# A change to a kernel

A Trainium2 kernel in raw Bass. Each change is traced through the code before it is run; then its result is given, and at the end why.

## The inputs

From the reference program:

~~~python
kernel_name = 'mk_gnn_ffn_d4_gnn_r32_202eb6'
~~~

The reference program's inputs, by name, type and shape:

~~~text
x: float32 [3125, 256]
src: int32 [50000]
dst: int32 [50000]
L0_gnn_W: float32 [256, 256]
L0_gnn_att_src: float32 [4, 64]
L0_gnn_att_dst: float32 [4, 64]
L0_gnn_bias: float32 [256]
L0_ffn_router_w: float32 [8, 256]
L0_ffn_w1: float32 [8, 256, 256]
L0_ffn_b1: float32 [8, 256]
L0_ffn_w2: float32 [8, 256, 256]
L0_ffn_b2: float32 [8, 256]
L1_gnn_W1: float32 [256, 256]
L1_gnn_a1_src: float32 [4, 64]
L1_gnn_a1_dst: float32 [4, 64]
L1_gnn_W2: float32 [256, 256]
L1_gnn_a2_src: float32 [1, 256]
L1_gnn_a2_dst: float32 [1, 256]
L1_ffn_U_i: float32 [256, 256]
L1_ffn_V_i: float32 [256, 256]
L1_ffn_b_i: float32 [256]
L1_ffn_U_f: float32 [256, 256]
L1_ffn_V_f: float32 [256, 256]
L1_ffn_b_f: float32 [256]
L1_ffn_U_c: float32 [256, 256]
L1_ffn_V_c: float32 [256, 256]
L1_ffn_b_c: float32 [256]
L1_ffn_U_o: float32 [256, 256]
L1_ffn_V_o: float32 [256, 256]
L1_ffn_b_o: float32 [256]
L2_gnn_W1: float32 [256, 256]
L2_gnn_b1: float32 [256]
L2_gnn_W2: float32 [256, 256]
L2_gnn_b2: float32 [256]
L2_gnn_W3: float32 [256, 256]
L2_gnn_b3: float32 [256]
L2_ffn_Wr: float32 [256, 8]
L2_ffn_br: float32 [8]
L2_ffn_ln_g: float32 [8, 256]
L2_ffn_ln_b: float32 [8, 256]
L2_ffn_W1: float32 [8, 256, 1024]
L2_ffn_b1: float32 [8, 1024]
L2_ffn_W2: float32 [8, 1024, 256]
L2_ffn_b2: float32 [8, 256]
L3_gnn_W: float32 [256, 256]
L3_ffn_Wg: float32 [256, 8]
L3_ffn_bg: float32 [8]
L3_ffn_W1: float32 [8, 256, 512]
L3_ffn_b1: float32 [8, 512]
L3_ffn_W2: float32 [8, 512, 256]
L3_ffn_b2: float32 [8, 256]
~~~

## The kernel

This version passes the check below. Parts that the changes do not touch are left out, as marked.

~~~python
import concourse.bass as bass
from concourse import mybir
from contextlib import ExitStack, contextmanager
N, E, D = 3125, 50000, 256
P, T = 125, 25
NN = N * N
HUGE = 1.0e30
CAP = 3.0e38
TOL = 2.0 ** -18
EPS = 1e-5
class Unit:
    def __init__(self, sem):
        self.sem, self.count, self.queue = sem, 0, []
class Program:
    NAMES = ("tensor", "vector", "scalar", "gpsimd", "sync")
    def __init__(self, nc, tag, lanes):
        self.nc = nc
        self.units = {n: Unit(nc.alloc_semaphore(f"{tag}_{n}")) for n in self.NAMES}
        self.lanes = [[nc.alloc_semaphore(f"{tag}_dma{i}"), 0] for i in range(lanes)]
    def add(self, name, fn, waits):
        u = self.units[name]
        u.count += 1
        u.queue.append((fn, [w for w in waits if w is not None], u.sem, 1))
        return (u.sem, u.count)
    def pe(self, fn, *waits):
        return self.add("tensor", fn, waits)
    def ve(self, fn, *waits):
        return self.add("vector", fn, waits)
    def se(self, fn, *waits):
        return self.add("scalar", fn, waits)
    def ge(self, fn, *waits):
        return self.add("gpsimd", fn, waits)
    def dma(self, lane, fn, *waits, by="sync"):
        at = self.lanes[lane]
        at[1] += 16
        self.units[by].queue.append((fn, [w for w in waits if w is not None], at[0], 16))
        return (at[0], at[1])
    def hold(self, name, *waits):
        self.units[name].queue.append((None, [w for w in waits if w is not None], None, 0))
    def flush(self):
        nc = self.nc
        with nc.Block() as block:
            for name in self.NAMES:
                queue, self.units[name].queue = self.units[name].queue, []
                def body(e, queue=queue):
                    passed = {}
                    if not queue:
                        e.nop()
                    for fn, waits, sem, by in queue:
                        for s, v in waits:
                            if passed.get(s.num, 0) < v:
                                e.wait_ge(s, v)
                                passed[s.num] = v
                        if fn is not None:
                            fn(e).then_inc(sem, by)
                block_of(block, name)(body)
    def numbers(self):
        nums = [u.sem.num for u in self.units.values()] + [s.num for s, _ in self.lanes]
        assert max(nums) - min(nums) + 1 == len(nums)
        return range(min(nums), max(nums) + 1)
    def rewind(self):
        for u in self.units.values():
            u.count = 0
        for lane in self.lanes:
            lane[1] = 0
def block_of(block, name):
    return {"tensor": block.tensor, "vector": block.vector, "scalar": block.scalar,
            "gpsimd": block.gpsimd, "sync": block.sync}[name]
class Ring:
    def __init__(self, items):
        self.items, self.free, self.at = list(items), [None] * len(items), -1
    def take(self):
        self.at = (self.at + 1) % len(self.items)
        return self.items[self.at], self.free[self.at], self.at
    def give(self, i, mark):
        self.free[i] = mark
def program(nc, a, upto=99, start=0):
    f32, bf16, i32 = mybir.dt.float32, mybir.dt.bfloat16, mybir.dt.int32
    ALU = mybir.AluOpType
    ACT = mybir.ActivationFunctionType
    AX = mybir.AxisListType
# ... lines 82 to 85 left out
    def sb(ctx, shape, dt=f32):
        names[0] += 1
        return ctx.enter_context(nc.sbuf_tensor(f"sb{names[0]}", shape, dt))
    @contextmanager
    def phase():
        with ExitStack() as ctx:
            yield ctx
            p.flush()
    A1 = nc.dram_tensor("adj", (NN + 128, 1), f32).ap()
    NEG = nc.dram_tensor("neg", (T, P, N), bf16).ap()
    ROWS = [nc.dram_tensor(f"rows{i}", (T * 4, P), f32).ap() for i in range(3)]
    KD = nc.dram_tensor("keys", (P, 400), f32).ap()
    adj = A1[0:NN, :].rearrange("(t p i) o -> t p (i o)", p=P, i=N)
    with top:
        PS = top.enter_context(nc.psum_tensor("ps", [128, 8, 512], f32))
        X = sb(top, [P, T, D])
        ident = sb(top, [128, 128])
# ... lines 103 to 106 left out
        dis1 = sb(top, [P, T])
        def bank(i, n=512, rows=128):
            return PS[0:rows, i, 0:n]
        def layernorm(ctx, src, dst, *waits):
            st = sb(ctx, [P, T, 6])
            mv = sb(ctx, [P, T, 2])
            rs = sb(ctx, [P, T, 2])
            for t in range(T):
                m = p.ve(lambda e, t=t: e.bn_stats(st[:, t, :], src[:, t, :]), *waits)
            for t in range(T):
                m = p.ve(lambda e, t=t: e.bn_aggr(mv[:, t, :], st[:, t, :]), m)
# ... lines 118 to 125 left out
        def evacuate(out, src, mark):
            turn[0] += 1
            if turn[0] % 2:
                return p.se(lambda e: e.activation(out, src, ACT.Copy), mark)
            return p.ve(lambda e: e.tensor_copy(out, src), mark)
        def transposed(src, dst, marks, banks):
            out = []
            for g in range(7):
                ts = range(4 * g, min(4 * g + 4, T))
                both = []
                for h in range(2):
                    b, free, i = banks.take()
                    def go(e, ts=ts, h=h, b=b):
                        for n, t in enumerate(ts):
                            r = e.transpose(PS[:, b, n * P:n * P + P],
                                            src[:, t, h * 128:h * 128 + 128], ident[0:P, 0:P])
                        return r
                    m = p.pe(go, free, marks[ts[-1]])
                    n = len(ts) * P
                    m = evacuate(dst[:, h, 500 * g:500 * g + n], bank(b, n), m)
                    banks.give(i, m)
                    both.append(m)
                out.append(both)
            return out
        def rows_gemm(XT, W, marks, banks, sink, *waits):
            for t0 in range(0, T, 2):
                ts = range(t0, min(t0 + 2, T))
                b, free, i = banks.take()
                def go(e, ts=ts, b=b):
                    for n, t in enumerate(ts):
                        for k in range(2):
                            r = e.matmul(PS[0:P, b, n * D:n * D + D], XT[:, k, t * P:t * P + P],
                                         W[:, k, :], start=k == 0, stop=k == 1)
                    return r
                m = p.pe(go, free, *marks[ts[-1] // 4], *marks[ts[0] // 4], *waits)
                banks.give(i, sink(b, ts, m))
        def small_gemm(XT, W, n, marks, b, free, *waits):
            def go(e):
                for t in range(T):
                    for k in range(2):
                        r = e.matmul(PS[0:P, b, t * n:t * n + n], XT[:, k, t * P:t * P + P],
                                     W[:, k, :], start=k == 0, stop=k == 1)
                return r
            return p.pe(go, free, *[m for ms in marks for m in ms], *waits)
        def broadcast_row(ap, parts):
            return ap.unsqueeze(0).broadcast_to([parts, ap.shape[0]])
# ... lines 172 to 178 left out
        def edges(ctx):
            C, G = 400, 40
            se_, de = sb(ctx, [P, C], i32), sb(ctx, [P, C], i32)
            key = sb(ctx, [P, C])
            R = sb(ctx, [P, P, G])
            Q = sb(ctx, [P, G, P])
# ... lines 185 to 232 left out
        with phase() as ctx:
# ... lines 234 to 239 left out
            for bk in range(T):
# ... lines 241 to 244 left out
                for g in range(7):
                    js = range(4 * g, min(4 * g + 4, T))
                    b, bfree, bi = banks.take()
                    def go(e, js=js, b=b, tile=tile):
                        for n, j in enumerate(js):
                            r = e.transpose(PS[0:P, b, n * P:n * P + P], tile[:, j, :], ident[0:P, 0:P])
                        return r
# ... lines 252 to 272 left out
        def to_rows(ctx, cols, n, ROW, bank_i, lane, *waits):
            k = T * n
            tmp = sb(ctx, [k, P])
            flat = cols.rearrange("p t n -> p (t n)")
            m = p.pe(lambda e: e.transpose(PS[0:k, bank_i, 0:P], flat, ident[0:P, 0:P]), *waits)
            m = p.se(lambda e: e.activation(tmp[:, :], PS[0:k, bank_i, 0:P], ACT.Copy), m)
            return p.dma(lane, lambda e: e.dma_start(ROW[0:k, :], tmp[:, :]), m)
        def from_row(row, ROW, n, h, lane, *waits):
            src = ROW[0:T * n, :].rearrange("(t n) i -> n t i", n=n)[h]
            return p.dma(lane, lambda e: e.dma_start(
                row[:, :].rearrange("p (t i) -> p t i", i=P),
                src.unsqueeze(0).broadcast_to([P, T, P])), *waits)
        def attention(ctx, H, C, HA, SD, loops, finish):
            M = sb(ctx, [P, T, H])
# ... lines 287 to 289 left out
            sc = sb(ctx, [P, T, H])
            with ExitStack() as c:
                SR = [sb(c, [P, N]) for _ in range(H)]
# ... lines 293 to 316 left out
                m = p.ve(lambda e: e.tensor_tensor(c1[:, :, :], d, M[:, :, :], ALU.subtract), m)
# ... lines 318 to 324 left out
            G = min(H, 2)
            R = [[sb(ctx, [P, N]) for _ in range(2)] for _ in range(G)]
            if C == 64:
                sets = [(range(0, T), 7)]
                cut = 14
            else:
                sets = [(range(0, 7), 1), (range(7, 13), 1), (range(13, 19), 1), (range(19, 25), 1)]
                cut = 7
            work = Ring([sb(ctx, [P, cut * P]) for _ in range(6)])
            ads = Ring([sb(ctx, [P, N if C == 64 else cut * P]) for _ in range(3 if C == 64 else 6)])
            whole = {}
            last = [[None, None] for _ in range(G)]
            ended = [None] * G
            pending = []
            def second(u):
                h, g, j, tiles, part, per, w, wi, ad, ai, ld, first_mark = u
                n, at0 = len(part) * P, (part[0] - tiles[0]) * P
                if loops and j in tiles and ld not in whole:
                    whole[ld] = p.ve(lambda e, at=(j - tiles[0]) * P: e.tensor_tensor(
                        ad[:, at:at + P], ad[:, at:at + P], ident[0:P, 0:P], ALU.add), ld)
                ld = whole.get(ld, ld)
                mk = p.se(lambda e: e.activation(w[:, 0:n], w[:, 0:n], ACT.Exp), first_mark)
                mk = p.ve(lambda e: e.scalar_tensor_tensor(
                    w[:, 0:n], w[:, 0:n], CAP, ad[:, at0:at0 + n], ALU.min, ALU.mult), mk, ld)
                if g == G - 1 and part[-1] == tiles[-1]:
                    ads.give(ai, mk)
                def go(e):
                    for t in part:
                        n = t - tiles[0]
                        b, at = 4 * g + n // per, (n % per) * (C + 1)
                        r = e.matmul(PS[0:P, b, at:at + C + 1], w[:, (t - part[0]) * P:(t - part[0]) * P + P],
                                     HA[:, j, h, :], start=(j == 0 and n % per == 0),
                                     stop=j == T - 1, skip_group_check=True)
                    return r
                mk = p.pe(go, mk, ended[g] if j == 0 else None)
                work.give(wi, mk)
                if j == T - 1 and part[-1] == tiles[-1]:
                    ended[g] = finish(h, tiles, per, 4 * g, mk)
            for h0 in range(0, H, G):
                rows = [[from_row(R[g][r], ROWS[1 + r], H, h0 + g, 12 + 2 * g + r, last[g][r])
                         for r in range(2)] for g in range(G)]
                for tiles, per in sets:
                    lo, n = tiles[0] * P, len(tiles) * P
                    for j in range(T):
                        ad, free, ai = ads.take()
                        ld = p.dma(1 + ai, lambda e, ad=ad, j=j, lo=lo, n=n: e.dma_start(
                            ad[:, 0:n], adj[j][:, lo:lo + n]), free)
                        for g in range(G):
                            h = h0 + g
                            for k in range(0, len(tiles), cut):
                                part = tiles[k:k + cut]
                                w, wfree, wi = work.take()
                                s0, s1 = part[0] * P, (part[-1] + 1) * P
                                last[g][0] = p.se(lambda e, w=w, j=j, h=h, g=g, s0=s0, s1=s1: e.activation(
                                    w[:, 0:s1 - s0], R[g][0][:, s0:s1], ACT.Identity, bias=SD[:, j, h:h + 1]),
                                    rows[g][0], wfree)
                                last[g][1] = p.ve(
                                    lambda e, w=w, j=j, h=h, g=g, s0=s0, s1=s1: e.scalar_tensor_tensor(
                                        w[:, 0:s1 - s0], R[g][1][:, s0:s1], s2[:, j, h:h + 1], w[:, 0:s1 - s0],
                                        ALU.add, ALU.max), rows[g][1], last[g][0])
                                pending.append((h, g, j, tiles, part, per, w, wi, ad, ai, ld, last[g][1]))
                                if len(pending) > 2:
                                    second(pending.pop(0))
            while pending:
                second(pending.pop(0))
        def gat(XTm, banks, ctx, XT, W, WN, AB, H, C, HA, SD):
            w = sb(ctx, [128, 2, D])
            wn = sb(ctx, [128, 2, D])
            ab = sb(ctx, [128, 2, 2 * H])
            wa = sb(ctx, [128, 2, 2 * H])
            l1 = p.dma(1, lambda e: e.dma_start(w[:, :, :], W.rearrange("(k p) n -> p k n", p=128)))
            l2 = p.dma(2, lambda e: e.dma_start(wn[:, :, :], WN.rearrange("(k p) n -> p k n", p=128)))
            l3 = p.dma(3, lambda e: e.dma_start(ab[:, :, :], AB.rearrange("(k p) n -> p k n", p=128)))
            b, free, i = banks.take()
            def go(e):
                for k in range(2):
                    for c in range(2):
                        r = e.matmul(PS[:, b, 64 * k:64 * k + 2 * H], wn[:, c, k * 128:k * 128 + 128],
                                     ab[:, c, :], start=c == 0, stop=c == 1)
                return r
            m = p.pe(go, l2, l3, free)
            for k in range(2):
                m2 = p.ve(lambda e, k=k: e.tensor_copy(wa[:, k, :], PS[:, b, 64 * k:64 * k + 2 * H]), m)
            banks.give(i, m2)
            b2, free, i = banks.take()
            m = small_gemm(XT, wa, 2 * H, XTm, b2, free, m2)
            m = p.ve(lambda e: e.tensor_copy(SD[:, :, :].rearrange("p t n -> p (t n)"),
                                             bank(b2, T * 2 * H, P)), m)
            banks.give(i, m)
            p.ge(lambda e: e.memset(HA[:, :, :, C:C + 1], 1.0))
            def sink(b, ts, m):
                return evacuate(HA[:, ts[0]:ts[-1] + 1, :, 0:C],
                                bank(b, len(ts) * D, P).rearrange("p (t h c) -> p t h c", h=H, c=C), m)
            rows_gemm(XT, w, XTm, banks, sink, l1)
        def numerators(base, n, per, C):
            out = []
            for b in range((n + per - 1) // per):
                k = min(per, n - b * per)
                out.append((b * per, k, PS[0:P, base + b, 0:k * (C + 1)].rearrange("p (t c) -> p t c", c=C + 1)))
            return out
        def normalised(rec, base, tiles, per, C, mark, then):
            for at, k, s in numerators(base, len(tiles), per, C):
                m = p.ve(lambda e, s=s, k=k: e.tensor_scalar(rec[:, 0:k, :], s[:, :, C:C + 1], 1e-16, None,
                                                             ALU.add), mark)
                m = p.ve(lambda e, k=k: e.reciprocal(rec[:, 0:k, :], rec[:, 0:k, :]), m)
                mark = then(tiles[0] + at, k, s[:, :, 0:C], rec[:, 0:k, :].broadcast_to([P, k, C]), m)
            return mark
        if start < 1 <= upto:
            with phase() as ctx:
                HA = sb(ctx, [P, T, 4, 65])
                SD = sb(ctx, [P, T, 8])
                with ExitStack() as c:
                    XN = sb(c, [P, T, D])
                    XT = sb(c, [128, 2, N])
# ... lines 439 to 449 left out
                def finish(h, tiles, per, base, mark):
                    def then(t0, k, s, r, m):
                        m = p.ve(lambda e: e.tensor_tensor(o[:, 0:k, :], s, r, ALU.mult), m)
                        end.append(m)
                        m = p.ve(lambda e: e.tensor_tensor(
                            o[:, 0:k, :], o[:, 0:k, :],
                            bias[:, 64 * h:64 * h + 64].unsqueeze(1).broadcast_to([P, k, 64]), ALU.add), m, bl)
                        m = p.ve(lambda e: e.tensor_scalar(o2[:, 0:k, :], o[:, 0:k, :], 0.0, None, ALU.min), m)
                        m = p.se(lambda e: e.activation(o2[:, 0:k, :], o2[:, 0:k, :], ACT.Exp), m)
                        m = p.ve(lambda e: e.scalar_tensor_tensor(o[:, 0:k, :], o[:, 0:k, :], 0.0,
                                                                  o2[:, 0:k, :], ALU.max, ALU.add), m)
                        x = X[:, t0:t0 + k, 64 * h:64 * h + 64]
                        return p.ve(lambda e: e.scalar_tensor_tensor(x, o[:, 0:k, :], -1.0, x,
                                                                     ALU.add, ALU.add), m)
                    end = []
                    normalised(rec, base, tiles, per, 64, mark, then)
                    return end[-1]
                attention(ctx, 4, 64, HA, SD, True, finish)
        def routing(ctx, XT, xm, Wr, bias, norm, banks):
            wr = sb(ctx, [128, 2, 8])
            L = sb(ctx, [P, T, 8])
            R = sb(ctx, [P, T, 8])
            O1, O2, K = sb(ctx, [P, T, 8]), sb(ctx, [P, T, 8]), sb(ctx, [P, T, 8])
            io = sb(ctx, [P, 8])
            s1 = sb(ctx, [P, T, 1])
            l1 = p.dma(14, lambda e: e.dma_start(wr[:, :, :], Wr.rearrange("(k p) n -> p k n", p=128)))
            i0 = p.ge(lambda e: e.iota(io[:, :], [[1, 8]], base=0, channel_multiplier=0,
                                       allow_small_or_imprecise_dtypes=True))
            b, free, i = banks.take()
            m = small_gemm(XT, wr, 8, xm, b, free, l1)
            lv = PS[0:P, b, 0:8 * T].rearrange("p (t n) -> p t n", n=8)
            if bias is not None:
                br = sb(ctx, [P, 8])
                l2 = p.dma(15, lambda e: e.dma_start(br[:, :], broadcast_row(bias, P)))
                m = p.ve(lambda e: e.tensor_tensor(L[:, :, :], lv, br[:, :].unsqueeze(1).broadcast_to([P, T, 8]),
                                                   ALU.add), m, l2)
            else:
                m = p.ve(lambda e: e.tensor_copy(L[:, :, :], lv), m)
            banks.give(i, m)
            sx = s1[:, :, :].broadcast_to([P, T, 8])
            iob = io[:, :].unsqueeze(1).broadcast_to([P, T, 8])
            def red(src, op, m):
                return p.ve(lambda e: e.tensor_reduce(s1[:, :, 0], src[:, :, :], AX.X, op), m)
            def tt(out, x, y, op, m, *w):
                return p.ve(lambda e: e.tensor_tensor(out[:, :, :], x[:, :, :] if x is not None else None, y, op),
                            m, *w)
            if norm is not None:
                m = red(L, ALU.max, m)
                m = tt(L, L, sx, ALU.subtract, m)
                m = p.se(lambda e: e.activation(L[:, :, :], L[:, :, :], ACT.Exp), m)
                m = red(L, ALU.add, m)
                m = p.ve(lambda e: e.reciprocal(s1[:, :, :], s1[:, :, :]), m)
                m = tt(L, L, sx, ALU.mult, m)
            def first(src, out, m):
                m = red(src, ALU.max, m)
                m = tt(K, src, sx, ALU.is_equal, m)
                m = p.ve(lambda e: e.scalar_tensor_tensor(K[:, :, :], K[:, :, :], -8.0, iob, ALU.mult, ALU.add),
                         m, i0)
                m = red(K, ALU.min, m)
                return tt(out, K, sx, ALU.is_equal, m)
            m = first(L, O1, m)
            m = p.ve(lambda e: e.scalar_tensor_tensor(R[:, :, :], O1[:, :, :], -HUGE, L[:, :, :],
                                                      ALU.mult, ALU.add), m)
            m = first(R, O2, m)
            m = tt(O1, O1, O2[:, :, :], ALU.add, m)
            if norm is not None:
                m = tt(O1, O1, L[:, :, :], ALU.mult, m)
                m = red(O1, ALU.add, m)
                if norm == "probs":
                    m = p.ve(lambda e: e.tensor_scalar(s1[:, :, :], s1[:, :, :], 1e-12, None, ALU.max), m)
                m = p.ve(lambda e: e.reciprocal(s1[:, :, :], s1[:, :, :]), m)
                m = tt(O1, O1, sx, ALU.mult, m)
            return O1, m
        def experts(ctx, XT, xm, Cw, cm, W1, b1, W2, b2, hid, scale, banks1, banks2, xready):
# ... lines 524 to 534 left out
            CT = sb(ctx, [8, N])
            b2s = sb(ctx, [8, D])
            l2 = p.dma(11, lambda e: e.dma_start(b2s[:, :], b2))
            for g in range(7):
                ts = range(4 * g, min(4 * g + 4, T))
                b, free, i = banks1.take()
                def go(e, ts=ts, b=b):
                    for n, t in enumerate(ts):
                        r = e.transpose(PS[0:8, b, n * P:n * P + P], Cw[:, t, :], ident[0:P, 0:P])
                    return r
# ... lines 545 to 549 left out
            for t0 in range(0, T, 2):
                ts = range(t0, min(t0 + 2, T))
                b, free, i = banks2.take()
                def go(e, ts=ts, b=b):
                    for n, t in enumerate(ts):
                        r = e.matmul(PS[0:P, b, n * D:n * D + D], CT[:, t * P:t * P + P], b2s[:, :],
                                     start=True, stop=True)
                    return r
# ... lines 558 to 564 left out
            def load(ex):
                i = ex % 2
                w = used[i]
                loads[ex] = [
                    p.dma(1 + 3 * i, lambda e, i=i, ex=ex: e.dma_start(
                        w1s[i][:, :, :], W1[ex].rearrange("(k p) n -> p k n", p=128)), w),
                    p.dma(2 + 3 * i, lambda e, i=i, ex=ex: e.dma_start(
                        w2s[i][:, :, :], W2[ex].rearrange("(k p) n -> p k n", p=128)), w),
                    p.dma(3 + 3 * i, lambda e, i=i, ex=ex: e.dma_start(b1s[i][:, :], b1[ex]), w)]
            def up(ex, g):
# ... lines 575 to 587 left out
                for c in range(nh):
                    b, free, bi = banks1.take()
                    def go(e, b=b, c=c):
                        for k in range(2):
                            r = e.matmul(bank(b, n), w1s[i][:, k, 128 * c:128 * c + 128], src(k),
                                         start=k == 0, stop=k == 1)
                        return r
# ... lines 595 to 601 left out
            def down(ex, g, ht, hi, ready):
# ... lines 603 to 605 left out
                for t0 in range(0, len(ts), 2):
                    pair = ts[t0:t0 + 2]
                    b, free, bi = banks2.take()
                    def go(e, b=b, pair=pair, t0=t0):
                        for n in range(len(pair)):
                            for c in range(nh):
                                r = e.matmul(PS[0:P, b, n * D:n * D + D],
                                             ht[:, c, (t0 + n) * P:(t0 + n) * P + P],
                                             w2s[i][:, c, :], start=c == 0, stop=c == nh - 1)
                        return r
# ... lines 616 to 639 left out
        if start < 2 <= upto:
            with phase() as ctx:
                XT = sb(ctx, [128, 2, N])
                banks = Ring(range(4))
                with ExitStack() as c:
                    XN = sb(c, [P, T, D])
# ... lines 646 to 653 left out
        if start < 3 <= upto:
            with phase() as ctx:
                H1 = sb(ctx, [P, T, D])
                with ExitStack() as c0:
                    HA = sb(c0, [P, T, 4, 65])
                    SD = sb(c0, [P, T, 8])
                    with ExitStack() as c:
                        XN = sb(c, [P, T, D])
                        XT = sb(c, [128, 2, N])
# ... lines 663 to 668 left out
                    def finish(h, tiles, per, base, mark):
                        def then(t0, k, s, r, m):
                            x = H1[:, t0:t0 + k, 64 * h:64 * h + 64]
                            m = p.ve(lambda e: e.tensor_tensor(x, s, r, ALU.mult), m)
                            end.append(m)
                            return p.ve(lambda e: e.tensor_scalar(x, x, 0.0, None, ALU.max), m)
                        end = []
                        return normalised(rec, base, tiles, per, 64, mark, then)
                    attention(c0, 4, 64, HA, SD, False, finish)
                    p.flush()
                with ExitStack() as c0:
                    HB = sb(c0, [P, T, 1, 257])
                    SD = sb(c0, [P, T, 2])
                    with ExitStack() as c:
                        XT = sb(c, [128, 2, N])
# ... lines 684 to 689 left out
                    def finish2(h, tiles, per, base, mark):
                        def then(t0, k, s, r, m):
                            m = p.ve(lambda e: e.tensor_tensor(o[:, :, :], s, r, ALU.mult), m)
                            x = X[:, t0:t0 + 1, :]
                            return p.ve(lambda e: e.tensor_tensor(x, x, o[:, :, :], ALU.add), m)
                        return normalised(rec, base, tiles, per, 256, mark, then)
                    attention(c0, 1, 256, HB, SD, False, finish2)
                    p.flush()
        if start < 4 <= upto:
            L, NC = 25, 125
            with ExitStack() as ctx:
                XG = sb(ctx, [128, 6, N])
                HS = sb(ctx, [128, 2, N])
                V = sb(ctx, [128, 2, 6, 128])
                with ExitStack() as c:
                    XT = sb(c, [128, 2, N])
                    U = sb(c, [128, 2, 6, 128])
                    bg = sb(c, [128, 6])
                    XN = sb(c, [P, T, D])
# ... lines 709 to 722 left out
                    for g in range(7):
                        n = min(500, N - 500 * g)
                        for m6 in range(6):
                            b, free, i = banks.take()
                            def go(e, b=b, m6=m6, g=g, n=n):
                                for k in range(2):
                                    r = e.matmul(bank(b, n), U[:, k, m6, :], XT[:, k, 500 * g:500 * g + n],
                                                 start=k == 0, stop=k == 1)
                                return r
# ... lines 732 to 751 left out
                with nc.Fori(0, NC):
                    flag = nc.values_load(go_on[0:1, 0:1], min_val=0, max_val=1)
                    nc.all_engine_barrier(sem_only=True)
                    with nc.If(flag == 1):
# ... lines 756 to 758 left out
                        for s in range(L):
# ... lines 760 to 762 left out
                            for b, gates in ((2 * (s % 2), (4, 5)), (2 * (s % 2) + 1, (0, 1, 2, 3))):
                                def go(e, b=b, gates=gates, hprev=hprev):
                                    for n, g6 in enumerate(gates):
                                        for k in range(2):
                                            r = e.matmul(PS[:, b, n * 128:n * 128 + NC], V[:, k, g6, :],
                                                         hprev(k), start=k == 0, stop=k == 1)
                                    return r
# ... lines 770 to 807 left out
                for t0 in range(0, T, 2):
                    ts = range(t0, min(t0 + 2, T))
                    b, free, i = banks.take()
                    def go(e, ts=ts, b=b):
                        for n, t in enumerate(ts):
                            for k in range(2):
                                r = e.transpose(PS[0:P, b, n * D + 128 * k:n * D + 128 * k + 128],
                                                HS[:, k, t * P:t * P + P], ident[:, :])
                        return r
# ... lines 817 to 820 left out
                p.flush()
        def convolution(ctx, banks, XT, xm, W, dis, HS, finish):
            w = sb(ctx, [128, 2, D])
            l1 = p.dma(1, lambda e: e.dma_start(w[:, :, :], W.rearrange("(k p) n -> p k n", p=128)))
            def sink(b, ts, m):
                k = len(ts)
                return p.ve(lambda e: e.tensor_tensor(
                    HS[:, ts[0]:ts[0] + k, :], bank(b, k * D, P).rearrange("p (t d) -> p t d", d=D),
                    dis[:, ts[0]:ts[0] + k].unsqueeze(2).broadcast_to([P, k, D]), ALU.mult), m)
# ... lines 830 to 834 left out
            for tiles in (range(0, half), range(half, T)):
                lo, n = tiles[0] * P, len(tiles) * P
                for j in range(T):
                    ad, free, i = ads.take()
                    ld = p.dma(2 + i, lambda e, ad=ad, j=j, lo=lo, n=n: e.dma_start(
                        ad[:, 0:n], adj[j][:, lo:lo + n]), free)
                    def go(e, ad=ad, j=j, tiles=tiles):
                        for n, t in enumerate(tiles):
                            r = e.matmul(PS[0:P, n // 2, (n % 2) * D:(n % 2) * D + D],
                                         ad[:, n * P:n * P + P], HS[:, j, :],
                                         start=(j == 0 and n % 2 == 0), stop=j == T - 1,
                                         skip_group_check=True)
                        return r
# ... lines 848 to 852 left out
        if start < 5 <= upto:
            with phase() as ctx:
                Y = sb(ctx, [P, T, D])
                XT = sb(ctx, [128, 2, N])
                HS = sb(ctx, [P, T, D])
# ... lines 858 to 860 left out
                for layer in (1, 2, 3):
                    with ExitStack() as c:
# ... lines 863 to 866 left out
                        xm = transposed(Y, XT, [None] * T, banks)
                        def finish(ts, s, m, layer=layer, bias=bias, bl=bl):
                            k = len(ts)
                            y, hs = Y[:, ts[0]:ts[0] + k, :], HS[:, ts[0]:ts[0] + k, :]
                            dd = dis0[:, ts[0]:ts[0] + k].unsqueeze(2).broadcast_to([P, k, D])
                            bb = bias[:, :].unsqueeze(1).broadcast_to([P, k, D])
                            m = end = p.ve(lambda e: e.tensor_tensor(y, s, hs, ALU.add), m)
                            m = p.ve(lambda e: e.tensor_tensor(y, y, dd, ALU.mult), m)
                            m = p.ve(lambda e: e.tensor_tensor(y, y, bb, ALU.add), m, bl)
                            if layer < 3:
                                p.ve(lambda e: e.tensor_scalar(y, y, 0.0, None, ALU.max), m)
                            else:
                                x = X[:, ts[0]:ts[0] + k, :]
                                p.ve(lambda e: e.tensor_tensor(x, x, y, ALU.add), m)
                            return end
                        convolution(c, banks, XT, xm, a[f"L2_gnn_W{layer}"], dis0, HS, finish)
                        p.flush()
        if start < 6 <= upto:
            with phase() as ctx:
                banks = Ring(range(4))
                XT = sb(ctx, [128, 2, N])
                Cw = sb(ctx, [P, T, 8])
                none = [()] * 7
                with ExitStack() as c0:
                    XN = sb(c0, [P, T, D])
# ... lines 892 to 904 left out
        if start < 7 <= upto:
            with phase() as ctx:
                Y = sb(ctx, [P, T, D])
                XT = sb(ctx, [128, 2, N])
                HS = sb(ctx, [P, T, D])
# ... lines 910 to 913 left out
                def finish3(ts, s, m):
                    k = len(ts)
                    dd = dis1[:, ts[0]:ts[0] + k].unsqueeze(2).broadcast_to([P, k, D])
                    x = X[:, ts[0]:ts[0] + k, :]
                    o, free, i = outs.take()
                    m = end = p.ve(lambda e: e.tensor_tensor(o[:, 0:k, :], s, dd, ALU.mult), m, free)
                    outs.give(i, p.ve(lambda e: e.tensor_tensor(x, x, o[:, 0:k, :], ALU.add), m))
                    return end
                convolution(ctx, banks, XT, xm, a["L3_gnn_W"], dis1, HS, finish3)
        if start < 8 <= upto:
            with phase() as ctx:
                XT = sb(ctx, [128, 2, N])
                banks = Ring(range(4))
                with ExitStack() as c:
                    XN = sb(c, [P, T, D])
# ... lines 929 to 967 left out
def kernel(**inputs):
# ... lines 969 to 973 left out
    for name, v in laid_out(inputs).items():
        arrays[f"in_{name}"] = v
        args[name] = nc.dram_tensor(f"in_{name}", v.shape, _mybir.dt.from_np(v.dtype), kind="ExternalInput").ap()
    args["out"] = nc.dram_tensor("out_0", (3125, 256), _mybir.dt.float32, kind="ExternalOutput").ap()
# ... lines 978 to 981 left out
~~~

## The check

Each version is built for the chip and then run in the instruction-level simulator with its race detector on. The run must end, and the outputs must be finite and agree with the reference within bounds. A version can fail by a data race, a semaphore race, a deadlock, NaN or inf, wrong values, a read of memory that it has not written, or a refusal by the build. The simulator fills memory that was never written with NaN and refuses most reads of bytes that still belong to an earlier tile.

## Change 1, to the kernel above

~~~diff
--- before.py
+++ after.py
@@ -123,11 +123,11 @@
                     dst[:, t, :], src[:, t, :], mv[:, t, 0:1], rs[:, t, 1:2], ALU.subtract, ALU.mult), m))
             return marks
         turn = [0]
-        def evacuate(out, src, mark):
+        def evacuate(out, src, *marks):
             turn[0] += 1
             if turn[0] % 2:
-                return p.se(lambda e: e.activation(out, src, ACT.Copy), mark)
-            return p.ve(lambda e: e.tensor_copy(out, src), mark)
+                return p.se(lambda e: e.activation(out, src, ACT.Copy), *marks)
+            return p.ve(lambda e: e.tensor_copy(out, src), *marks)
         def transposed(src, dst, marks, banks):
             out = []
             for g in range(7):
@@ -287,6 +287,7 @@
             c1 = sb(ctx, [P, T, H])
             c2 = sb(ctx, [P, T, H])
             s2 = sb(ctx, [P, T, H])
+            s8 = sb(ctx, [P, T, H])
             sc = sb(ctx, [P, T, H])
             with ExitStack() as c:
                 SR = [sb(c, [P, N]) for _ in range(H)]
@@ -314,7 +315,8 @@
                 m = p.ve(lambda e: e.tensor_tensor(c1[:, :, :], M[:, :, :], d, ALU.add), m)
                 m = p.ve(lambda e: e.scalar_tensor_tensor(M[:, :, :], c1[:, :, :], 0.2, c1[:, :, :],
                                                           ALU.mult, ALU.max), m)
-                m = p.ve(lambda e: e.tensor_tensor(c1[:, :, :], d, M[:, :, :], ALU.subtract), m)
+                m = p.ve(lambda e: e.tensor_scalar(c1[:, :, :], d, 0.8, None, ALU.mult), m)
+                m = p.ve(lambda e: e.tensor_scalar(s8[:, :, :], SD[:, :, 0:H], 0.8, None, ALU.mult), m)
                 m = p.ve(lambda e: e.scalar_tensor_tensor(c2[:, :, :], d, 0.2, M[:, :, :],
                                                           ALU.mult, ALU.subtract), m)
                 p.ve(lambda e: e.tensor_scalar(s2[:, :, :], SD[:, :, 0:H], 0.2, None, ALU.mult), m)
@@ -322,71 +324,122 @@
                 r2 = to_rows(c, c2[:, :, :], H, ROWS[2], 2, 17, m)
                 p.hold("sync", r1, r2)
                 p.flush()
+            wide = C > 128
             G = min(H, 2)
             R = [[sb(ctx, [P, N]) for _ in range(2)] for _ in range(G)]
-            if C == 64:
-                sets = [(range(0, T), 7)]
-                cut = 14
-            else:
-                sets = [(range(0, 7), 1), (range(7, 13), 1), (range(13, 19), 1), (range(19, 25), 1)]
-                cut = 7
-            work = Ring([sb(ctx, [P, cut * P]) for _ in range(6)])
-            ads = Ring([sb(ctx, [P, N if C == 64 else cut * P]) for _ in range(3 if C == 64 else 6)])
+            sets = ([range(0, 7), range(7, 13), range(13, 19), range(19, 25)] if wide else
+                    [range(0, 9), range(9, 17), range(17, 25)])
+            most = len(sets[0])
+            work = Ring([sb(ctx, [P, most * P]) for _ in range(9)])
+            ads = Ring([sb(ctx, [P, most * P]) for _ in range(5 if wide else 4)])
+            turned = Ring([sb(ctx, [C + 1, most * P]) for _ in range(G)]) if not wide else None
+            spare = Ring((6, 7))
             whole = {}
             last = [[None, None] for _ in range(G)]
+            added = [[None, None] for _ in range(G)]
             ended = [None] * G
-            pending = []
+            pending, later = [], []
+            count = [0]
+            def closing(g, h, tiles, mark):
+                if wide:
+                    for n, t in enumerate(tiles):
+                        s = PS[0:P, n, 0:C + 1].unsqueeze(1)
+                        ends = yield from finish(h, t, 1, s, mark)
+                        ended[g] = ends
+                    return
+                OT, free, oi = turned.take()
+                marks = []
+                for b, (lo, n) in enumerate(pieces(tiles)):
+                    marks.append(evacuate(OT[:, lo:lo + n], PS[0:C + 1, 3 * g + b, 0:n], mark, free))
+                ended[g] = marks
+                yield
+                for t0 in range(0, len(tiles), 5):
+                    ts = tiles[t0:t0 + 5]
+                    b, bfree, bi = spare.take()
+                    def go(e, b=b, t0=t0, k=len(ts)):
+                        for n in range(k):
+                            r = e.transpose(PS[0:P, b, n * (C + 1):(n + 1) * (C + 1)],
+                                            OT[:, (t0 + n) * P:(t0 + n + 1) * P], ident[0:C + 1, 0:C + 1])
+                        return r
+                    m = p.pe(go, bfree, *marks)
+                    turned.give(oi, m)
+                    yield
+                    s = PS[0:P, b, 0:len(ts) * (C + 1)].rearrange("p (t c) -> p t c", c=C + 1)
+                    end = yield from finish(h, ts[0], len(ts), s, m)
+                    spare.give(bi, end)
+                    yield
+            def pieces(tiles):
+                k = 3 if len(tiles) == 9 else 4
+                return [(t * P, k * P) for t in range(0, len(tiles), k)]
+            def advance():
+                if later and next(later[0], "end") == "end":
+                    later.pop(0)
             def second(u):
-                h, g, j, tiles, part, per, w, wi, ad, ai, ld, first_mark = u
-                n, at0 = len(part) * P, (part[0] - tiles[0]) * P
+                h, g, j, tiles, w, wi, ad, ai, ld, first_mark = u
+                n = len(tiles) * P
                 if loops and j in tiles and ld not in whole:
                     whole[ld] = p.ve(lambda e, at=(j - tiles[0]) * P: e.tensor_tensor(
                         ad[:, at:at + P], ad[:, at:at + P], ident[0:P, 0:P], ALU.add), ld)
                 ld = whole.get(ld, ld)
-                mk = p.se(lambda e: e.activation(w[:, 0:n], w[:, 0:n], ACT.Exp), first_mark)
+                mk = p.se(lambda e: e.activation(w[:, 0:n], w[:, 0:n], ACT.Exp, bias=s2[:, j, h:h + 1]),
+                          first_mark)
                 mk = p.ve(lambda e: e.scalar_tensor_tensor(
-                    w[:, 0:n], w[:, 0:n], CAP, ad[:, at0:at0 + n], ALU.min, ALU.mult), mk, ld)
-                if g == G - 1 and part[-1] == tiles[-1]:
-                    ads.give(ai, mk)
+                    w[:, 0:n], w[:, 0:n], CAP, ad[:, 0:n], ALU.min, ALU.mult), mk, ld)
+                masked.setdefault(ai, []).append(mk)
+                if g == G - 1:
+                    ads.give(ai, masked.pop(ai))
                 def go(e):
-                    for t in part:
-                        n = t - tiles[0]
-                        b, at = 4 * g + n // per, (n % per) * (C + 1)
-                        r = e.matmul(PS[0:P, b, at:at + C + 1], w[:, (t - part[0]) * P:(t - part[0]) * P + P],
-                                     HA[:, j, h, :], start=(j == 0 and n % per == 0),
-                                     stop=j == T - 1, skip_group_check=True)
+                    if wide:
+                        for n in range(len(tiles)):
+                            r = e.matmul(PS[0:P, n, 0:C + 1], w[:, n * P:n * P + P], HA[:, j, h, :],
+                                         start=j == 0, stop=j == T - 1)
+                    else:
+                        for b, (lo, k) in enumerate(pieces(tiles)):
+                            r = e.matmul(PS[0:C + 1, 3 * g + b, 0:k], HA[:, j, h, :], w[:, lo:lo + k],
+                                         start=j == 0, stop=j == T - 1)
                     return r
-                mk = p.pe(go, mk, ended[g] if j == 0 else None)
+                mk = p.pe(go, mk, *((ended[g] or []) if j == 0 else []))
                 work.give(wi, mk)
-                if j == T - 1 and part[-1] == tiles[-1]:
-                    ended[g] = finish(h, tiles, per, 4 * g, mk)
+                if j == T - 1:
+                    end = closing(g, h, tiles, mk)
+                    next(end, None)
+                    later.append(end)
+                else:
+                    advance()
+            masked = {}
             for h0 in range(0, H, G):
-                rows = [[from_row(R[g][r], ROWS[1 + r], H, h0 + g, 12 + 2 * g + r, last[g][r])
-                         for r in range(2)] for g in range(G)]
-                for tiles, per in sets:
+                rows = [[from_row(R[g][0], ROWS[1], H, h0 + g, 12 + 2 * g, last[g][0]),
+                         from_row(R[g][1], ROWS[2], H, h0 + g, 13 + 2 * g, *added[g])] for g in range(G)]
+                for tiles in sets:
                     lo, n = tiles[0] * P, len(tiles) * P
                     for j in range(T):
                         ad, free, ai = ads.take()
                         ld = p.dma(1 + ai, lambda e, ad=ad, j=j, lo=lo, n=n: e.dma_start(
-                            ad[:, 0:n], adj[j][:, lo:lo + n]), free)
+                            ad[:, 0:n], adj[j][:, lo:lo + n]), *(free or []))
                         for g in range(G):
                             h = h0 + g
-                            for k in range(0, len(tiles), cut):
-                                part = tiles[k:k + cut]
-                                w, wfree, wi = work.take()
-                                s0, s1 = part[0] * P, (part[-1] + 1) * P
-                                last[g][0] = p.se(lambda e, w=w, j=j, h=h, g=g, s0=s0, s1=s1: e.activation(
-                                    w[:, 0:s1 - s0], R[g][0][:, s0:s1], ACT.Identity, bias=SD[:, j, h:h + 1]),
-                                    rows[g][0], wfree)
-                                last[g][1] = p.ve(
-                                    lambda e, w=w, j=j, h=h, g=g, s0=s0, s1=s1: e.scalar_tensor_tensor(
-                                        w[:, 0:s1 - s0], R[g][1][:, s0:s1], s2[:, j, h:h + 1], w[:, 0:s1 - s0],
-                                        ALU.add, ALU.max), rows[g][1], last[g][0])
-                                pending.append((h, g, j, tiles, part, per, w, wi, ad, ai, ld, last[g][1]))
-                                if len(pending) > 2:
-                                    second(pending.pop(0))
-            while pending:
-                second(pending.pop(0))
+                            w, wfree, wi = work.take()
+                            last[g][0] = p.se(lambda e, w=w, j=j, h=h, g=g, lo=lo, n=n: e.activation(
+                                w[:, 0:n], R[g][0][:, lo:lo + n], ACT.Relu, bias=s8[:, j, h:h + 1]),
+                                rows[g][0], wfree)
+                            count[0] += 1
+                            adder = p.ge if count[0] % 3 == 0 and not wide else p.ve
+                            last[g][1] = adder(
+                                lambda e, w=w, g=g, lo=lo, n=n: e.tensor_tensor(
+                                    w[:, 0:n], w[:, 0:n], R[g][1][:, lo:lo + n], ALU.add),
+                                rows[g][1], last[g][0])
+                            added[g][count[0] % 3 == 0] = last[g][1]
+                            pending.append((h, g, j, tiles, w, wi, ad, ai, ld, last[g][1]))
+                            if len(pending) > 3:
+                                second(pending.pop(0))
+                    while wide and pending:
+                        second(pending.pop(0))
+                    while wide and later:
+                        advance()
+                while pending:
+                    second(pending.pop(0))
+            while later:
+                advance()
         def gat(XTm, banks, ctx, XT, W, WN, AB, H, C, HA, SD):
             w = sb(ctx, [128, 2, D])
             wn = sb(ctx, [128, 2, D])
@@ -416,19 +469,10 @@
                 return evacuate(HA[:, ts[0]:ts[-1] + 1, :, 0:C],
                                 bank(b, len(ts) * D, P).rearrange("p (t h c) -> p t h c", h=H, c=C), m)
             rows_gemm(XT, w, XTm, banks, sink, l1)
-        def numerators(base, n, per, C):
-            out = []
-            for b in range((n + per - 1) // per):
-                k = min(per, n - b * per)
-                out.append((b * per, k, PS[0:P, base + b, 0:k * (C + 1)].rearrange("p (t c) -> p t c", c=C + 1)))
-            return out
-        def normalised(rec, base, tiles, per, C, mark, then):
-            for at, k, s in numerators(base, len(tiles), per, C):
-                m = p.ve(lambda e, s=s, k=k: e.tensor_scalar(rec[:, 0:k, :], s[:, :, C:C + 1], 1e-16, None,
-                                                             ALU.add), mark)
-                m = p.ve(lambda e, k=k: e.reciprocal(rec[:, 0:k, :], rec[:, 0:k, :]), m)
-                mark = then(tiles[0] + at, k, s[:, :, 0:C], rec[:, 0:k, :].broadcast_to([P, k, C]), m)
-            return mark
+        def reciprocals(rec, k, s, C, mark):
+            m = p.ve(lambda e: e.tensor_scalar(rec[:, 0:k, :], s[:, :, C:C + 1], 1e-16, None, ALU.add), mark)
+            m = p.ve(lambda e: e.reciprocal(rec[:, 0:k, :], rec[:, 0:k, :]), m)
+            return rec[:, 0:k, :].broadcast_to([P, k, C]), m
         if start < 1 <= upto:
             with phase() as ctx:
                 HA = sb(ctx, [P, T, 4, 65])
@@ -447,23 +491,21 @@
                 o = sb(ctx, [P, 7, 64])
                 o2 = sb(ctx, [P, 7, 64])
                 bl = p.dma(10, lambda e: e.dma_start(bias[:, :], broadcast_row(a["L0_gnn_bias"], P)))
-                def finish(h, tiles, per, base, mark):
-                    def then(t0, k, s, r, m):
-                        m = p.ve(lambda e: e.tensor_tensor(o[:, 0:k, :], s, r, ALU.mult), m)
-                        end.append(m)
-                        m = p.ve(lambda e: e.tensor_tensor(
-                            o[:, 0:k, :], o[:, 0:k, :],
-                            bias[:, 64 * h:64 * h + 64].unsqueeze(1).broadcast_to([P, k, 64]), ALU.add), m, bl)
-                        m = p.ve(lambda e: e.tensor_scalar(o2[:, 0:k, :], o[:, 0:k, :], 0.0, None, ALU.min), m)
-                        m = p.se(lambda e: e.activation(o2[:, 0:k, :], o2[:, 0:k, :], ACT.Exp), m)
-                        m = p.ve(lambda e: e.scalar_tensor_tensor(o[:, 0:k, :], o[:, 0:k, :], 0.0,
-                                                                  o2[:, 0:k, :], ALU.max, ALU.add), m)
-                        x = X[:, t0:t0 + k, 64 * h:64 * h + 64]
-                        return p.ve(lambda e: e.scalar_tensor_tensor(x, o[:, 0:k, :], -1.0, x,
-                                                                     ALU.add, ALU.add), m)
-                    end = []
-                    normalised(rec, base, tiles, per, 64, mark, then)
-                    return end[-1]
+                def finish(h, t0, k, s, mark):
+                    r, m = reciprocals(rec, k, s, 64, mark)
+                    end = m = p.ve(lambda e: e.tensor_tensor(o[:, 0:k, :], s[:, :, 0:64], r, ALU.mult), m)
+                    m = p.ve(lambda e: e.tensor_tensor(
+                        o[:, 0:k, :], o[:, 0:k, :],
+                        bias[:, 64 * h:64 * h + 64].unsqueeze(1).broadcast_to([P, k, 64]), ALU.add), m, bl)
+                    m = p.ve(lambda e: e.tensor_scalar(o2[:, 0:k, :], o[:, 0:k, :], 0.0, None, ALU.min), m)
+                    yield
+                    m = p.se(lambda e: e.activation(o2[:, 0:k, :], o2[:, 0:k, :], ACT.Exp), m)
+                    yield
+                    m = p.ve(lambda e: e.scalar_tensor_tensor(o[:, 0:k, :], o[:, 0:k, :], 0.0,
+                                                              o2[:, 0:k, :], ALU.max, ALU.add), m)
+                    x = X[:, t0:t0 + k, 64 * h:64 * h + 64]
+                    p.ve(lambda e: e.scalar_tensor_tensor(x, o[:, 0:k, :], -1.0, x, ALU.add, ALU.add), m)
+                    return end
                 attention(ctx, 4, 64, HA, SD, True, finish)
         def routing(ctx, XT, xm, Wr, bias, norm, banks):
             wr = sb(ctx, [128, 2, 8])
@@ -666,14 +708,13 @@
                         gat(xm, banks, c, XT, a["L1_gnn_W1T"], a["L1_gnn_W1"], a["L1_gnn_AB1"], 4, 64, HA, SD)
                         p.flush()
                     rec = sb(c0, [P, 7, 1])
-                    def finish(h, tiles, per, base, mark):
-                        def then(t0, k, s, r, m):
-                            x = H1[:, t0:t0 + k, 64 * h:64 * h + 64]
-                            m = p.ve(lambda e: e.tensor_tensor(x, s, r, ALU.mult), m)
-                            end.append(m)
-                            return p.ve(lambda e: e.tensor_scalar(x, x, 0.0, None, ALU.max), m)
-                        end = []
-                        return normalised(rec, base, tiles, per, 64, mark, then)
+                    def finish(h, t0, k, s, mark):
+                        x = H1[:, t0:t0 + k, 64 * h:64 * h + 64]
+                        r, m = reciprocals(rec, k, s, 64, mark)
+                        end = m = p.ve(lambda e: e.tensor_tensor(x, s[:, :, 0:64], r, ALU.mult), m)
+                        yield
+                        p.ve(lambda e: e.tensor_scalar(x, x, 0.0, None, ALU.max), m)
+                        return end
                     attention(c0, 4, 64, HA, SD, False, finish)
                     p.flush()
                 with ExitStack() as c0:
@@ -687,12 +728,13 @@
                         p.flush()
                     rec = sb(c0, [P, 1, 1])
                     o = sb(c0, [P, 1, 256])
-                    def finish2(h, tiles, per, base, mark):
-                        def then(t0, k, s, r, m):
-                            m = p.ve(lambda e: e.tensor_tensor(o[:, :, :], s, r, ALU.mult), m)
-                            x = X[:, t0:t0 + 1, :]
-                            return p.ve(lambda e: e.tensor_tensor(x, x, o[:, :, :], ALU.add), m)
-                        return normalised(rec, base, tiles, per, 256, mark, then)
+                    def finish2(h, t0, k, s, mark):
+                        r, m = reciprocals(rec, 1, s, 256, mark)
+                        end = m = p.ve(lambda e: e.tensor_tensor(o[:, :, :], s[:, :, 0:256], r, ALU.mult), m)
+                        x = X[:, t0:t0 + 1, :]
+                        p.ve(lambda e: e.tensor_tensor(x, x, o[:, :, :], ALU.add), m)
+                        return [end]
+                        yield
                     attention(c0, 1, 256, HB, SD, False, finish2)
                     p.flush()
         if start < 4 <= upto:
~~~

### Trace

1. The hunks in order.
   - `evacuate` takes `*marks`.
   - `s8` [P,T,H] is added.
   - `c1` becomes 0.8·d, and `s8` becomes 0.8·SD.
   - The attention loop is rebuilt: `sets` of 9/8/8 or 7/6/6/6 tiles, `work` of 9, `ads` of 4 or 5, `turned` (two SBUF tiles of 65 rows), and `spare` banks 6 and 7. Accumulators sit in banks 3g+b (narrow) or n (wide). Generators `closing`/`advance` are added, the Exp bias is `s2`, and the add is split between `p.ge` and `p.ve` through `adder`.
   - `numerators`/`normalised` give way to `reciprocals`.
   - The three finish functions become generators.

2. `evacuate`: do old callers still fit? `transposed` and `sink` pass one mark, and `add` drops None. `out` and `src` are parameters, so the delayed lambdas bind correctly. Closed.

3. Is the algebra the same? The old value is max(s+d−M, 0.2s+0.2d−M). The new one is Relu(0.8d+0.8s) + (0.2d−M), with 0.2s added as the Exp bias. For s+d=x this gives 0.8·max(x,0)+0.2x−M, the leaky value minus M. `c2` stays 0.2d−M. `c1` is overwritten with wait `m`, after the `M` op that read it. The `s8` and `c2` ops follow with waits. The line that sends `c1` to rows is left out, but the printed `r2` takes the mark of `c2`, whose count is above that of `c1`. `s2` and `s8` are read only after `p.flush()`.

4. Overflow: a non-neighbour can make Exp infinite. `ALU.min` with `CAP` runs before the multiply by `ad`, giving 3e38·0=0. The clamp is kept, and the products reaching the matmul are finite.

5. PSUM map, narrow.
   - `pieces(range(0,9))` gives (0,375),(375,375),(750,375). Eight tiles give (0,500),(500,500). Each fits 512 fp32.
   - Banks 3g+b are 0..2 for g=0 and 3..5 for g=1, so they do not meet spare 6 and 7.
   - The matmul has stationary `HA[:, j, h, :]` [125,65] and moving `w` [125,375 or 500], and writes [65,·]. That is HAᵀ·w, the transposed numerator with the denominator in row 64.
   - `start=j == 0` opens one group per bank, so the Trainium skill's PSUM page warning about a second first_mm clearing another group's bits finds no second group there.

6. PSUM map, wide: banks 0..6 take 257 columns each, with one group per bank. G=1, so nothing else is in them. `spare` is never taken.

7. Is a bank overwritten before evacuation? At j=24 `second` builds `closing` and calls `next(end, None)` at once. In narrow mode this emits all evacuations and sets `ended[g]`. The next j=0 PE entry comes later in the FIFO `pending` and waits `*ended[g]`. Bank 3g+2 is idle in the 8-tile sets. Its evacuation was already waited for at set 1's j=0, and PE keeps that order. In wide mode `finish2` reaches `return [end]` before any yield, so the first `next` handles all seven tiles. `ended` is the last multiply, whose DVE count covers the earlier ones.

8. Can `turned` be retaken with a stale `free`? There are two slots, and closings alternate g=0, g=1, so slot 0 returns one set later. After the first `next`, phase 1 needs four advances per group (transpose, two finish yields, give) and there are two groups (5+4 or 5+3). With the ending call that makes 9 per closing and 18 for both. Between closings of one g, 48 seconds have j≠24 and each calls `advance()`. So `turned.give` has run. The later slot 1 has the same margin. Closed by the count.

9. Transposes: input `OT` is [65,125], identity `ident[0:65,0:65]`, output [125,65] at n·65; five make 325 columns. They wait on all evacuation marks, so every byte read is written: 9 tiles give 1125 columns, and 8 give 1000. The bank is given back with `end`, the multiply that last reads `s`. `end` is assigned before the bias add, so `spare.give(bi, end)` holds a single mark, and it goes in as `bfree`.

10. Shared `rec`, `o`, `o2`: could two finishes overlap? `later` advances only its head, so narrow finishes do not interleave. The next `rec` write waits on a PE mark only. However, the DVE op emitted after the old multiply waits on that multiply and stands earlier on the same queue, so the multiply has completed. The next write to `o` waits on the reciprocal's DVE count, above every earlier DVE op. `o2` is written after a wait on that newer count too, and ACT's Exp was awaited by the preceding DVE op. `finish2` follows the same chain. `o` has 7 slots for k≤5.

11. `work` ring of 9: an entry is popped once four are pending, so `work.give` precedes reuse nine takes later. Per slot the order is ACT Relu (waits `wfree`), DVE or GpSimd add (waits Relu), ACT Exp (waits add), DVE mask, PE. Every link is a mark. The mask reads `w` and `ad` at [0:n], which both now hold the same tile set.

12. `ads`: (j,g=1) is popped when (j+2,g=0) is appended, before the j+4 take. In wide mode j is popped at j+3 against a ring of 5. `masked[ai]` gathers both heads' marks and passes them as `*(free or [])`. The identity add is keyed by `ld`; g=0 makes it and g=1 finds it. It fires only for j in `tiles`, so each diagonal is added once per head pair. Lanes are 1..4 or 1..5, away from 10 and 12..15, and each reused lane waits for consumers of its last load.

13. Reloading `R` at h0=2: `R[g][0]` waits on the last Relu. `R[g][1]` has readers on two engines. Counts 3, 9, 15… fall to g=0 and 6, 12… to g=1, on GpSimd, and the rest on DVE. `added[g]` holds the newest of each, and both are passed as `*added[g]`. The Trainium skill's GPSIMD page says consecutive Pool instructions do not synchronise cores. The semaphore counts complete instructions here, and no add reads another's output, so the warning does not bite.

14. Legality: GpSimd adds only fp32 SBUF operands. The multiply has one PSUM input, `s`, with `r` in SBUF. The Relu and Exp biases are [P,1] columns.

15. Deadlock: every wait names a mark emitted earlier, and each queue keeps emission order, so no cycle can form. The generator's `later.pop(0)` happens on its end, and the final loops drain both lists before the flush.

16. Space: narrow work+ads+turned is 40500+18000+9000=67500 bytes, against 42000+37500=79500. Wide is 31500+17500=49000 against 42000. Narrow shrinks apart from 400 bytes of `s8`. The wide stage has 25 KB rows twice rather than four times and stays well under the narrow one.

17. Delayed lambdas: `closing.go` captures `OT`, fixed per generator, and binds b, t0 and k. `second.go` uses its own call's locals. The Relu and add lambdas bind w, g, lo and n by default.

18. Weighing: no fault survives. The riskiest access is the reload of `R[g][1]` with readers on two engines, closed by `*added[g]`. Next is the reuse of `turned`, closed by 18 advances against 48. The forecast is that the version passes, with the remaining doubt in the unprinted lines.

Verdict before the run: it passes the check (chance of passing: 86 in 100).

### Result

The version passed the check.

## Why change 1 passed

A near version was refused by the build:

~~~text
ValueError: I-8029: Engine Pool is invalid for TensorScalarPtr instruction. Must be DVE. A scalar_tensor_tensor runs only on the Vector engine (DVE), and the compiler refuses the program. Use nc.vector.scalar_tensor_tensor
  line 93, in phase: p.flush()
  line 56, in flush: block_of(block, name)(body)
  line 55, in body: fn(e).then_inc(sem, by)
  line 384, in <lambda>: mk = masker(lambda e: e.scalar_tensor_tensor(
~~~

From that version to this one (the hunks that bear on the fault; 2 others are left out):

~~~diff
--- before.py
+++ after.py
@@ -335,4 +337,5 @@
             whole = {}
             last = [[None, None] for _ in range(G)]
+            added = [[None, None] for _ in range(G)]
             ended = [None] * G
             pending, later = [], []
@@ -379,8 +382,7 @@
                         ad[:, at:at + P], ad[:, at:at + P], ident[0:P, 0:P], ALU.add), ld)
                 ld = whole.get(ld, ld)
-                mk = p.se(lambda e: e.activation(w[:, 0:n], w[:, 0:n], ACT.Exp), first_mark)
-                count[0] += 1
-                masker = p.ge if count[0] % 3 == 0 and not wide else p.ve
-                mk = masker(lambda e: e.scalar_tensor_tensor(
+                mk = p.se(lambda e: e.activation(w[:, 0:n], w[:, 0:n], ACT.Exp, bias=s2[:, j, h:h + 1]),
+                          first_mark)
+                mk = p.ve(lambda e: e.scalar_tensor_tensor(
                     w[:, 0:n], w[:, 0:n], CAP, ad[:, 0:n], ALU.min, ALU.mult), mk, ld)
                 masked.setdefault(ai, []).append(mk)
@@ -407,6 +409,6 @@
             masked = {}
             for h0 in range(0, H, G):
-                rows = [[from_row(R[g][r], ROWS[1 + r], H, h0 + g, 12 + 2 * g + r, last[g][r])
-                         for r in range(2)] for g in range(G)]
+                rows = [[from_row(R[g][0], ROWS[1], H, h0 + g, 12 + 2 * g, last[g][0]),
+                         from_row(R[g][1], ROWS[2], H, h0 + g, 13 + 2 * g, *added[g])] for g in range(G)]
                 for tiles in sets:
                     lo, n = tiles[0] * P, len(tiles) * P
@@ -419,10 +421,13 @@
                             w, wfree, wi = work.take()
                             last[g][0] = p.se(lambda e, w=w, j=j, h=h, g=g, lo=lo, n=n: e.activation(
-                                w[:, 0:n], R[g][0][:, lo:lo + n], ACT.Identity, bias=SD[:, j, h:h + 1]),
+                                w[:, 0:n], R[g][0][:, lo:lo + n], ACT.Relu, bias=s8[:, j, h:h + 1]),
                                 rows[g][0], wfree)
-                            last[g][1] = p.ve(
-                                lambda e, w=w, j=j, h=h, g=g, lo=lo, n=n: e.scalar_tensor_tensor(
-                                    w[:, 0:n], R[g][1][:, lo:lo + n], s2[:, j, h:h + 1], w[:, 0:n],
-                                    ALU.add, ALU.max), rows[g][1], last[g][0])
+                            count[0] += 1
+                            adder = p.ge if count[0] % 3 == 0 and not wide else p.ve
+                            last[g][1] = adder(
+                                lambda e, w=w, g=g, lo=lo, n=n: e.tensor_tensor(
+                                    w[:, 0:n], w[:, 0:n], R[g][1][:, lo:lo + n], ALU.add),
+                                rows[g][1], last[g][0])
+                            added[g][count[0] % 3 == 0] = last[g][1]
                             pending.append((h, g, j, tiles, w, wi, ad, ai, ld, last[g][1]))
                             if len(pending) > 3:
~~~

One place where this change could break was the work moved to the Pool engine. The near version chose `masker = p.ge if count[0] % 3 == 0 and not wide else p.ve` and issued `e.scalar_tensor_tensor` through it. The build stopped there: "Engine Pool is invalid for TensorScalarPtr instruction. Must be DVE", at `mk = masker(lambda e: e.scalar_tensor_tensor(`. The rule, that `scalar_tensor_tensor` runs only on the Vector engine, comes from the message.

This version keeps the mask on `mk = p.ve(lambda e: e.scalar_tensor_tensor(`. The choice moves to `adder = p.ge if count[0] % 3 == 0 and not wide else p.ve`, whose instruction is a plain `e.tensor_tensor(... ALU.add)` on SBUF operands. That form became possible because the scaled terms left the instruction: Relu takes `bias=s8[:, j, h:h + 1]`, and Exp takes `bias=s2[:, j, h:h + 1]`.

Sharing the adds leaves `R[g][1]` with readers on two engines. `added[g][count[0] % 3 == 0] = last[g][1]` keeps the newest mark of each, and the reload waits on `*added[g]`. No run of a version without that wait is shown.

On a chip. No chip run of this version is shown, and a pass in the simulator leaves that open.

The trace in hindsight. The forecast was right. Step 14 came nearest to the deciding point: "GpSimd adds only fp32 SBUF operands". It checked the operands and did not name the limit on `scalar_tensor_tensor`, nor that the mask stays on `p.ve`. Step 13 rightly closes the two-engine reload with `*added[g]`. Step 16 is false in "25 KB rows twice rather than four times": N is 3125 in fp32, so a row takes 12500 bytes; the wide stage has two, 25000 bytes in all, against 50000 in the narrow one. Its other totals recount correctly. Step 1 calls `advance` a generator, but it has no `yield`: it is a plain function that steps the generator at the head of `later`. Step 8 holds: 18 advances against 48. Step 3 leans on a left-out line for `c1` reaching its rows; the pass settles that doubt in the simulator.

To carry over. When a change lets a loop alternate between the Vector and Pool engines, check that each instruction kind issued through the choice is accepted on Pool, `scalar_tensor_tensor` not being so. Then check that any reload of a shared operand waits for the newest reader on both engines.
